# Second gathered tile per pass in the middle aggregation passes, with part of the low-half split of P moved from GpSimd to the Vector engine

A Trainium2 kernel in raw Bass, reviewed for correctness before it was run.

## The reference

~~~python
import numpy as np
import jax
import jax.numpy as jnp
def _softmax(x, axis=-1):
    return jax.nn.softmax(x, axis=axis)
def _gelu(x):
    return jax.nn.gelu(x, approximate=True)
def _silu(x):
    return jax.nn.silu(x)
def _sigmoid(x):
    return jax.nn.sigmoid(x)
def _layernorm(x, axis=-1, eps=1e-05):
    m = jnp.mean(x, axis=axis, keepdims=True)
    v = jnp.var(x, axis=axis, keepdims=True)
    return (x - m) / jnp.sqrt(v + eps)
def _scatter_add(tgt, idx, src, axis=0):
    return tgt.at[idx].add(src)
def _segment_sum(src, seg, n):
    return jax.ops.segment_sum(src, seg, n)
kernel_name = 'mk_xattn_seq_d2_seqx_r4_074207'
def setup_inputs(seed: int=0):
    np.random.seed(seed)
    _w = jnp.asarray
    def _rec_inputs():
        import jax
        import jax.numpy as jnp
        _rk = jax.random.key(seed)
        x = 0.0002279 + 0.9999 * jax.random.normal(jax.random.fold_in(_rk, 1), (2, 512, 1024), jnp.float32)
        _lenS = 512 - jax.random.randint(jax.random.fold_in(_rk, 7), (2,), 0, max(1, 512 // 4) + 1, jnp.int32)
        _lenS2 = 1024 - jax.random.randint(jax.random.fold_in(_rk, 8), (2,), 0, max(1, 1024 // 4) + 1, jnp.int32)
        _ctx_4096P = jax.random.normal(jax.random.fold_in(_rk, 11), (2, 16, 1024), jnp.float32)
        _ctx_4096c = jax.random.dirichlet(jax.random.fold_in(_rk, 511), 0.3 * jnp.ones((16,), jnp.float32), (2, 1024))
        _ctx_4096t = jnp.einsum('bsk,bkd->bsd', _ctx_4096c, _ctx_4096P)
        _ctx_4096t = _ctx_4096t * jax.lax.rsqrt(jnp.mean(jnp.square(_ctx_4096t)) + 1e-12) * 0.953939
        ctx_4096 = -0.000702761 + 1.00443 * (_ctx_4096t + 0.3 * jax.random.normal(jax.random.fold_in(_rk, 611), (2, 1024, 1024), jnp.float32))
        fside_BxSxS_0 = -0.000132966 + 0.0502041 * jax.random.normal(jax.random.fold_in(_rk, 12), (2, 512, 512), jnp.float32)
        return (x, ctx_4096, fside_BxSxS_0)
    x, ctx_4096, fside_BxSxS_0 = _rec_inputs()
    def _L0_xattn_setup():
        import jax, jax.numpy as jnp
        import numpy as np
        K = 8
        NUM_BLOCKS = 4
        SLOPE = 0.01
        def _lrelu(x):
            return jnp.where(x >= 0, x, SLOPE * x)
        def _knn_indices(xyz, k):
            sq = jnp.sum(xyz * xyz, axis=1)
            d2 = sq[:, :, None] + sq[:, None, :] - 2.0 * jnp.einsum('bdn,bdm->bnm', xyz, xyz)
            _, idx = jax.lax.top_k(-d2, k)
            return idx
        def _group_point(p, idx_t):
            return jnp.take_along_axis(p[:, :, None, :], idx_t, axis=3)
        key = jax.random.key(seed)
        k1, k2, k3, k4 = jax.random.split(key, 4)
        b, n, d = (4, 1024, 64)
        xyz = jax.random.normal(k1, (b, 3, n), dtype=jnp.float32)
        points = jax.random.normal(k2, (b, d, n), dtype=jnp.float32)
        w_center = jax.random.normal(k3, (NUM_BLOCKS, d, d), dtype=jnp.float32) * 0.05
        w_neighbor = jax.random.normal(k4, (NUM_BLOCKS, d, d), dtype=jnp.float32) * 0.05
        return {'xyz': xyz, 'points': points, 'w_center': w_center, 'w_neighbor': w_neighbor}
    _L0_xattn_all = _L0_xattn_setup()
    _L0_xattn_in = {k: v for k, v in _L0_xattn_all.items() if k in ()}
    del _L0_xattn_all
    def _L1_xattn_setup():
        import jax, jax.numpy as jnp
        import numpy as np
        B, N, C, K = (8, 1024, 64, 30)
        EPS_BN = 1e-05
        TINY = 1e-20
        def _knn(p, k):
            xx = jnp.sum(p * p, axis=1)
            pd = 2.0 * jnp.einsum('bdn,bdm->bnm', p, p) - xx[:, :, None] - xx[:, None, :]
            return jax.lax.top_k(pd, k)[1]
        def _bn(h, g, b):
            mu = jnp.mean(h, axis=(0, 1, 2), keepdims=True)
            var = jnp.var(h, axis=(0, 1, 2), keepdims=True)
            return (h - mu) * jax.lax.rsqrt(var + EPS_BN) * g + b
        def _forward(x_loc, x, W1, g1, b1, W2, g2, b2, W3, g3, b3, k):
            Bsz = x.shape[0]
            idx = _knn(x_loc, k)
            bidx = jnp.arange(Bsz)[:, None, None]
            pts = x_loc.transpose(0, 2, 1)
            rel = pts[bidx, idx] - pts[:, :, None, :]
            xr, yr, zr = (rel[..., 0], rel[..., 1], rel[..., 2])
            sxy2 = xr * xr + yr * yr
            r2 = sxy2 + zr * zr
            rho = jnp.sqrt(jnp.maximum(r2, TINY))
            sxy = jnp.sqrt(jnp.maximum(sxy2, TINY))
            deg_r = r2 < TINY
            deg_p = sxy2 < TINY
            theta = jnp.arctan2(jnp.where(deg_r, 0.0, zr), jnp.where(deg_r, 1.0, sxy))
            phi = jnp.arctan2(jnp.where(deg_p, 0.0, yr), jnp.where(deg_p, 1.0, xr))
            sph = jnp.stack([rho, theta, phi], axis=-1)
            feat = jnp.concatenate([sph, sph - jnp.mean(sph, axis=-1, keepdims=True)], axis=-1)
            lrelu = lambda h: jax.nn.leaky_relu(h, 0.2)
            h = lrelu(_bn(feat @ W1.T, g1, b1))
            h = lrelu(_bn(h @ W2.T, g2, b2))
            h = lrelu(_bn(h @ W3.T, g3, b3))
            att = jax.nn.softmax(h[..., 0], axis=-1)
            xk = x.transpose(0, 2, 1)[bidx, idx]
            agg = jnp.einsum('bnkc,bnk->bnc', xk, att)
            return x + agg.transpose(0, 2, 1)
        key = jax.random.key(seed)
        ks = jax.random.split(key, 12)
        return {'x_loc': jax.random.normal(ks[0], (B, 3, N), jnp.float32), 'x': jax.random.normal(ks[1], (B, C, N), jnp.float32), 'W1': jax.random.normal(ks[2], (6, 6), jnp.float32) * 0.4, 'g1': 1.0 + 0.1 * jax.random.normal(ks[3], (6,), jnp.float32), 'b1': 0.1 * jax.random.normal(ks[4], (6,), jnp.float32), 'W2': jax.random.normal(ks[5], (3, 6), jnp.float32) * 0.4, 'g2': 1.0 + 0.1 * jax.random.normal(ks[6], (3,), jnp.float32), 'b2': 0.1 * jax.random.normal(ks[7], (3,), jnp.float32), 'W3': jax.random.normal(ks[8], (1, 3), jnp.float32) * 0.4, 'g3': 1.0 + 0.1 * jax.random.normal(ks[9], (1,), jnp.float32), 'b3': 0.1 * jax.random.normal(ks[10], (1,), jnp.float32), 'k': K}
    _L1_xattn_all = _L1_xattn_setup()
    _L1_xattn_in = {k: v for k, v in _L1_xattn_all.items() if k in ('W1', 'g1', 'b1', 'W2', 'g2', 'b2', 'W3', 'g3', 'b3')}
    del _L1_xattn_all
    return {'x': x, 'ctx_4096': ctx_4096, 'fside_BxSxS_0': fside_BxSxS_0, 'L1_xattn_W1': _L1_xattn_in['W1'], 'L1_xattn_g1': _L1_xattn_in['g1'], 'L1_xattn_b1': _L1_xattn_in['b1'], 'L1_xattn_W2': _L1_xattn_in['W2'], 'L1_xattn_g2': _L1_xattn_in['g2'], 'L1_xattn_b2': _L1_xattn_in['b2'], 'L1_xattn_W3': _L1_xattn_in['W3'], 'L1_xattn_g3': _L1_xattn_in['g3'], 'L1_xattn_b3': _L1_xattn_in['b3']}
def reference(x, ctx_4096, fside_BxSxS_0, L1_xattn_W1, L1_xattn_g1, L1_xattn_b1, L1_xattn_W2, L1_xattn_g2, L1_xattn_b2, L1_xattn_W3, L1_xattn_g3, L1_xattn_b3):
    import jax
    import jax.numpy as jnp
    def _L0_xattn_ref(xyz, points, w_center, w_neighbor):
        import jax, jax.numpy as jnp
        import numpy as np
        K = 8
        NUM_BLOCKS = 4
        SLOPE = 0.01
        def _lrelu(x):
            return jnp.where(x >= 0, x, SLOPE * x)
        def _knn_indices(xyz, k):
            sq = jnp.sum(xyz * xyz, axis=1)
            d2 = sq[:, :, None] + sq[:, None, :] - 2.0 * jnp.einsum('bdn,bdm->bnm', xyz, xyz)
            _, idx = jax.lax.top_k(-d2, k)
            return idx
        def _group_point(p, idx_t):
            return jnp.take_along_axis(p[:, :, None, :], idx_t, axis=3)
        idx = _knn_indices(xyz, K)
        idx_t = jnp.transpose(idx, (0, 2, 1))[:, None, :, :]
        for i in range(NUM_BLOCKS):
            shortcut = points
            p = _lrelu(points)
            g = _group_point(p, idx_t)
            c = jnp.einsum('oi,bin->bon', w_center[i], p)
            gn = jnp.einsum('oi,bikn->bokn', w_neighbor[i], g)
            points = (c + gn.sum(axis=2)) / (K + 1.0) + shortcut
        return points
    def _L1_xattn_ref(x_loc, x, W1, g1, b1, W2, g2, b2, W3, g3, b3, k):
        import jax, jax.numpy as jnp
        import numpy as np
        B, N, C, K = (8, 1024, 64, 30)
        EPS_BN = 1e-05
        TINY = 1e-20
        def _knn(p, k):
            xx = jnp.sum(p * p, axis=1)
            pd = 2.0 * jnp.einsum('bdn,bdm->bnm', p, p) - xx[:, :, None] - xx[:, None, :]
            return jax.lax.top_k(pd, k)[1]
        def _bn(h, g, b):
            mu = jnp.mean(h, axis=(0, 1, 2), keepdims=True)
            var = jnp.var(h, axis=(0, 1, 2), keepdims=True)
            return (h - mu) * jax.lax.rsqrt(var + EPS_BN) * g + b
        def _forward(x_loc, x, W1, g1, b1, W2, g2, b2, W3, g3, b3, k):
            Bsz = x.shape[0]
            idx = _knn(x_loc, k)
            bidx = jnp.arange(Bsz)[:, None, None]
            pts = x_loc.transpose(0, 2, 1)
            rel = pts[bidx, idx] - pts[:, :, None, :]
            xr, yr, zr = (rel[..., 0], rel[..., 1], rel[..., 2])
            sxy2 = xr * xr + yr * yr
            r2 = sxy2 + zr * zr
            rho = jnp.sqrt(jnp.maximum(r2, TINY))
            sxy = jnp.sqrt(jnp.maximum(sxy2, TINY))
            deg_r = r2 < TINY
            deg_p = sxy2 < TINY
            theta = jnp.arctan2(jnp.where(deg_r, 0.0, zr), jnp.where(deg_r, 1.0, sxy))
            phi = jnp.arctan2(jnp.where(deg_p, 0.0, yr), jnp.where(deg_p, 1.0, xr))
            sph = jnp.stack([rho, theta, phi], axis=-1)
            feat = jnp.concatenate([sph, sph - jnp.mean(sph, axis=-1, keepdims=True)], axis=-1)
            lrelu = lambda h: jax.nn.leaky_relu(h, 0.2)
            h = lrelu(_bn(feat @ W1.T, g1, b1))
            h = lrelu(_bn(h @ W2.T, g2, b2))
            h = lrelu(_bn(h @ W3.T, g3, b3))
            att = jax.nn.softmax(h[..., 0], axis=-1)
            xk = x.transpose(0, 2, 1)[bidx, idx]
            agg = jnp.einsum('bnkc,bnk->bnc', xk, att)
            return x + agg.transpose(0, 2, 1)
        return _forward(x_loc, x, W1, g1, b1, W2, g2, b2, W3, g3, b3, k)
    x = _L0_xattn_ref(ctx_4096, x, fside_BxSxS_0, fside_BxSxS_0)
    x = _L1_xattn_ref(ctx_4096, x, L1_xattn_W1, L1_xattn_g1, L1_xattn_b1, L1_xattn_W2, L1_xattn_g2, L1_xattn_b2, L1_xattn_W3, L1_xattn_g3, L1_xattn_b3, 30)
    return x
_drawn_inputs = setup_inputs
def setup_inputs(seed=0):
    import zlib
    import numpy as np
    out = dict(_drawn_inputs(seed))
    spreads = {}
    factors = {}
    for name, (base, spread) in spreads.items():
        noise = np.random.default_rng([zlib.crc32(name.encode()), seed]).standard_normal(out[name].shape)
        drawn = base * np.exp(spread * noise) if base else spread * noise
        out[name] = jnp.asarray(drawn.astype(out[name].dtype))
    for name, factor in factors.items():
        out[name] = (out[name] * factor).astype(out[name].dtype)
    return out
~~~

## The kernel before

This version passed the check below.

Parts that the change does not touch are left out, as marked.

~~~python
from contextlib import ExitStack
import numpy as np
import concourse.bass as bass
from concourse import mybir
F32 = mybir.dt.float32
F32R = mybir.dt.float32r
BF16 = mybir.dt.bfloat16
U32 = mybir.dt.uint32
ALU = mybir.AluOpType
ACT = mybir.ActivationFunctionType
AX_X = mybir.AxisListType.X
P = 128
HALF = 512
K0 = 8
K1 = 30
KP = 32
BLOCKS = 4
SLOPE0 = 0.01
SLOPE1 = 0.2
EPS_BN = 1e-5
TINY = 1e-20
REMOVED = -1.0e38
PI = float(np.pi)
def build(nc, x, ctx, fside, W1, g1, b1, W2, g2, b2, W3, g3, b3, out):
    B, N, C = x.shape
    D = ctx.shape[1]
    CT = C // P
    KT = D // P
    NT = N // P
    TILES = B * NT
    NH = N // HALF
    AB = N // P
    CH = 4
    CHUNKS = TILES // CH
    ITS = B * BLOCKS
    GN = 8
    NG = P // GN
    NS = 6
    U = TILES * K1
    CUTS = (HALF, HALF, HALF, 704)
    PIECES = [((t * P, CUTS[t], 0), (CUTS[t], N, 1)) if t < 4 else ((min(t, 6) * P, N, 1),) for t in range(NT)]
    TURN_IN = {2: {(0, KT - 1): 1}, NT: {}}
    def pieces_done(T):
        return (T // NT) * sum(len(q) for q in PIECES) + sum(len(q) for q in PIECES[:T % NT + 1])
    MIRROR = [[r for r in (range(t + 1, 4), range(max(4, t + 1), NT)) if len(r)] for t in range(NT)]
    def mirrors_done(T):
        return (T // NT) * sum(len(q) for q in MIRROR) + sum(len(q) for q in MIRROR[:T % NT + 1])
    with ExitStack() as st:
        def sb(name, shape, dt):
            return st.enter_context(nc.sbuf_tensor(name, shape, dt))
        def sem(name):
            return st.enter_context(nc.semaphore(name))
        with nc.sbuf_tensor("p_first", [P, KT, N], F32) as p_first:
            pass
        pts_h = sb("pts_h", [P, KT, N], F32R)
        with nc.sbuf_tensor("p_second", [P, KT, N], F32) as p_second:
# ... lines 57 to 59 left out
        with nc.sbuf_tensor("scores0", [P, NT, N], F32) as scores0:
# ... lines 61 to 63 left out
        X = sb("X", [P, B, NT, C], F32)
        with nc.sbuf_tensor("w_raw", [P, 2, CT, C], F32) as w_raw:
# ... lines 66 to 89 left out
        p_d = [nc.dram_tensor(f"p_rows{i}", [N, C], F32, kind="Internal").ap() for i in range(B)]
        a_rows = nc.dram_tensor("a_rows", [CHUNKS, P, P], BF16, kind="Internal").ap()
        bank = [st.enter_context(nc.psum_tensor(f"bank{i}", [P, HALF], F32)) for i in range(6)]
        two = st.enter_context(nc.psum_tensor("bank67", [P, 2, HALF], F32))
# ... lines 94 to 97 left out
        SC = 4
# ... lines 99 to 104 left out
        diag_g = scratch[:, (SC + 1) * N:(SC + 2) * N]
        p_h, p_l = pts_h[:, :, 0:HALF], pts_l[:, :, 0:HALF]
        q_h, q_l = pts_h[:, :, HALF:N], pts_l[:, :, HALF:N]
        NB = 6
        KH = K1 // 2
# ... lines 110 to 120 left out
        l_tmp = scratch[:, 4864:4992]
        aT = more[:, 2, 0:HALF].bitcast(BF16).rearrange("p (n y) -> p n y", y=2)
        rT = scratch[:, 0:512].bitcast(BF16).rearrange("p (n y) -> p n y", y=2)
        att_q = more[:, 0:2, :].rearrange("p s n -> p (s n)").bitcast(BF16) \
            .rearrange("p (n i y) -> p n i y", i=4, y=2)
        GP = 2 * GN
        oa = [scratch[:, 512 + 1024 * i:1536 + 1024 * i].bitcast(BF16).rearrange("p (n a) -> p n a", n=GP)
              for i in range(2)]
        mv = [scratch[:, 2560 + 1024 * i:3584 + 1024 * i].bitcast(BF16)
              .rearrange("p (n i r) -> p n i r", n=GP, i=4) for i in range(2)]
        eq = [scratch[:, 5280 + 256 * i:5536 + 256 * i].bitcast(BF16).rearrange("p (n r) -> p n r", n=GP)
              for i in range(2)]
        iota_a = scratch[:, 4992:5056].bitcast(BF16)
        iota_k = scratch[:, 5056:5072].bitcast(BF16)
        att_flat = [nbr[i][:].rearrange("p m n -> p (m n)") for i in range(2)]
        att_T = [a.rearrange("p (h r t n) -> p h r t n", h=2, r=AB, t=CH) for a in att_flat]
        xT = [(p_h, p_l), (q_h, q_l)]
        AHEAD = 6
        def parts(n):
            m = n % NT
            if n < AHEAD:
                a = x_flat[:, 4 * N + n * HALF:4 * N + (n + 1) * HALF]
                return a, x_flat[:, 7 * N + n % 2 * HALF:7 * N + (n % 2 + 1) * HALF], a
            return p_first[:, m, 0:HALF], p_second[:, m, 0:HALF], p_second[:, m, 0:HALF]
        SUMS = {3: ((0,), (1,)), 4: ((0, 1),), 5: ((0, 1),), 6: ((0, 1),), 7: ((0,), (1,))}
        G_FIRST = min(SUMS)
        sums = [more[:, 3 - i // 2, i % 2 * HALF:(i % 2 + 1) * HALF] for i in range(4)]
        def gathered(it):
            return len(SUMS.get(it, ()))
        def tiles_gathered(it):
            return sum(gathered(i) for i in range(it))
        def landed(it, e, n):
            of = SUMS[it][e]
            i = of[n % len(of)]
            return i, sum(K0 // len(t) for q in SUMS if q < it for t in SUMS[q] if i in t) + n // len(of) + 1
        def own_landed(it, e):
            i = SUMS[it][e][0]
            return i, sum(t[0] == i for q in SUMS if q <= it for t in SUMS[q])
        def joined(it, e):
            return sum(len(t) > 1 for q in SUMS if q < it for t in SUMS[q]) + sum(len(t) > 1 for t in SUMS[it][:e + 1])
        def slots(a, n=1):
            return scratch[:, a * U:(a + n) * U]
        tmp = two[:, :, 0:U]
        def pair(a):
            return slots(a, 2).rearrange("p (h n) -> p h n", h=2)
        def bn_col(a, n):
            return bank[7][:, U + a:U + a + n]
        s_w = [sem(f"w{i}_loaded") for i in range(2)]
        s_stage = [sem(f"stage_loaded{i}") for i in range(KT)]
        s_prm = sem("params_loaded")
        s_const = sem("consts_ready")
        s_wh = sem("w_high_ready")
        s_wl = sem("w_low_ready")
        s_ph = sem("pts_high_ready")
        s_pl0 = sem("pts0_low_ready")
        s_pl1 = sem("pts1_low_ready")
        s_turn = sem("gram_block_turned")
        s_tc = sem("gram_block_mirrored")
        s_sq = sem("squares_ready")
# ... lines 180 to 182 left out
        s_g = sem("gram_ready")
        s_gc = sem("gram_copied")
        s_v = sem("scores_ready")
        s_v0 = sem("first_scores_ready")
        s_add = [sem(f"squares_added{i}") for i in range(2)]
        s_top = sem("topk_step")
        s_near = sem("nearest_removed")
        s_sel = sem("selection_done")
        s_adj = sem("adj_ready")
        s_diag = sem("adj_diagonal_ready")
        s_adjT = sem("adj_transposed")
        s_nbr = sem("nbr_ready")
        s_dg = sem("gram_diagonal_ready")
        s_x = [sem(f"x_loaded{i}") for i in range(4)]
        s_p32 = sem("p_ready")
        s_pr = sem("p_halves_ready")
        s_p0 = sem("p_high_ready")
        s_p1 = sem("p_low_ready")
        s_wm = sem("wp_done")
        s_qh = sem("q_high_ready")
        s_ql = sem("q_low_ready")
        s_m = sem("agg_done")
        s_pd = [sem(f"p_rows_stored{i}") for i in range(NT)]
        s_sum = [sem(f"rows_landed{i}") for i in range(4)]
        s_own = [sem(f"own_rows_copied{i}") for i in range(4)]
        s_join = sem("sums_joined")
        s_gt = sem("gathered_q_turned")
        s_gqh = sem("gathered_q_high_ready")
        s_gql = sem("gathered_q_low_ready")
        s_xu = sem("x_updated")
        s_link = sem("dve_link")
        s_af = sem("a_index_ready")
        s_aT = sem("a_index_transposed")
        s_ar = sem("a_row_ready")
        s_arow = sem("a_rows_stored")
        s_bc = [sem(f"a_broadcast{i}") for i in range(NB)]
        s_oh = sem("onehot_ready")
# ... lines 220 to 246 left out
        MLP = {e: n + 1 for n, e in enumerate(
            ("sqrt", "atan", "bn1s", "bn1a", "bn2s", "bn2a", "bn3s", "bn3a", "exp"))}
        DONE = {"sqrt": 1, "atan": 2, "bn1s": 3, "bn1a": 9, "bn2s": 10, "bn2a": 13, "bn3s": 14, "bn3a": 15,
                "exp": 16}
        STEPS = 3 * (KP // 8) - 1
        FIRST_STEPS = [(0, n) for n in range(8)] + [(T, n + 8 - 8 * T) for n in range(3) for T in (0, 1)] + [(1, 3), (1, 4)]
# ... lines 253 to 255 left out
        STEP_LIST = FIRST_STEPS[82:] + [q for n in range(6) for q in ((NT - 1, 5 + n), (NT + n % 2, n // 2))] \
            + [(T, n) for Q in range(NT + 2, TILES, 2) for n in range(3) for T in (Q, Q + 1)] \
            + [(T, n) for Q in range(NT, TILES, 2) for n in range(3, STEPS) for T in (Q, Q + 1)]
        FIRST_STEPS = FIRST_STEPS[:82]
        STEPS_AT = (2, 3, 2, 3, 2, 3, 2, 2, 2, 2, 1, 2, 2, 1, 2, 1)
        SEL_AT, done = {}, 0
        for g in range(16 * ITS):
            n = STEPS_AT[g % 16] + (5 if g == 0 else 0)
            if done < len(STEP_LIST):
                SEL_AT[g], done = STEP_LIST[done:done + n], done + n
        ADJ_AT = {3: (8, 9), 6: (10, 11), 9: (12, 13), 14: (14, 15)}
        W_AT = NT * 4
        ROWS_AT = {30: 0, 33: 1, 36: 2, 44: 3}
        TURN_AT = {g + (2 if c < CHUNKS - 1 else 1): c for g, c in ROWS_AT.items()}
        G0 = max(SEL_AT) + 1
        M0 = G0 + TILES + 2
        NET = [(0,), (1,), (2,), (3,), (4,), ((5, 0),), ((5, 1),), ((5, 2),), ((6, 0),), ((6, 1), (7, 0)), ((7, 1), (8, 0)),
# ... lines 273 to 275 left out
        def gathered_at(it, m):
            return m + 2 - (NT - gathered(it))
        def turned_bank(it, e):
            return bank[(2 * CT * it + 2 * CT - 3 + e) % 3]
        MIXED = (2, 3, 4, 5, 6, 7, 9, 10, 11, 13)
        FIRST_NEEDS = (1, 1, 2, 3, 4, 5, 8, 8, 9, 12)
        NET_AT = {M0 + i: items for i, items in enumerate(NET)}
        T0 = M0 + len(NET)
        S0 = T0 + 6
        S_END = 2 * (16 * ITS - S0)
        TAIL = 4
        block = st.enter_context(nc.Block())
        def tail_groups(i):
            c, t = i // CH, i % CH
            if c == 0:
                n = 2 * NG - S_END
                return range(S_END + n * t // CH // 2 * 2, S_END + n * (t + 1) // CH // 2 * 2)
            return range(NG * (c + 1) + TAIL * t, NG * (c + 1) + TAIL * (t + 1)) if c < CHUNKS - 1 else range(0)
        @block.sync
        def _(sp):
# ... lines 296 to 324 left out
            for i, (t0, t1) in enumerate(((0, 6), (6, 8))):
                sp.wait_ge(s_p1, AHEAD)
                sp.wait_ge(s_v, TILES - 2 if i else NT - 1)
                sp.dma_start(X[:, 1, t0:t1], x[1].rearrange("(t p) c -> p t c", p=P)[:, t0:t1]) \
# ... lines 329 to 335 left out
            def store_p(n):
                it, m = n // NT, n % NT
                sp.wait_ge(s_p32, n + 1)
                sp.dma_start(p_d[it % B][m * P:(m + 1) * P, :], p_second[:, m, 0:HALF]).then_inc(s_pd[m], 16)
                e = m - NT + gathered(it)
                if e >= 0:
                    if tiles_gathered(it):
                        sp.wait_ge(s_gt, tiles_gathered(it))
                    i, count = own_landed(it, e)
                    sp.dma_start(sums[i], p_second[:, m, 0:HALF]).then_inc(s_own[i], 16)
            STORE_AT = {3: range(3), 6: (3, 4), 8: (5,), 10: (6,), 12: (7,)}
            for c in range(CHUNKS):
# ... lines 348 to 375 left out
        def _(pool):
# ... lines 377 to 393 left out
            def low_part(k, hf):
                cols = slice(hf * HALF, (hf + 1) * HALF)
                pool.wait_ge(s_ph, KT + KT * hf + k + 1)
                pool.tensor_tensor(pts_l[:, k, cols], stage[k][:, cols], pts_h[:, k, cols].bitcast(F32),
                                   ALU.subtract).then_inc(s_pl1, 1)
            def add_norm(T):
                if T in (1, NT + 1):
# ... lines 401 to 417 left out
            def w_low(n):
                t, hi = n % CT, n // CT
                pool.wait_ge(s_wh, n + 1)
                pool.tensor_tensor(wT[:, 1 - hi, t, :], w_raw[:, 1 - hi, t, :], wT[:, hi, t, :].bitcast(F32),
                                   ALU.subtract).then_inc(s_wl, 1)
            def gram_diagonal(T):
                cols = slice((T - NT) * P, (T - NT + 1) * P)
# ... lines 425 to 448 left out
            def p_join(n):
                pool.wait_ge(s_pr, 2 * (n + 1))
                a, b, p = parts(n)
                pool.tensor_tensor(p, a, b, ALU.subtract).then_inc(s_p32, 1)
            def p_low(n):
                it, m = n // NT, n % NT
                pool.wait_ge(s_p0, n + 1)
                if it >= G_FIRST:
                    pool.wait_ge(s_pd[m], 16 * (it - G_FIRST + 1))
                    e = m - NT + gathered(it)
                    if e >= 0:
                        i, count = own_landed(it, e)
                        pool.wait_ge(s_own[i], 16 * count)
                pool.tensor_tensor(p_l[:, m, :], parts(n)[2], p_h[:, m, :].bitcast(F32), ALU.subtract).then_inc(s_p1, 1)
            diagonal(4)
            p_join(0)
# ... lines 465 to 475 left out
            for n in range(4):
                p_low(n)
            diagonal(6)
            gram_diagonal(11)
            p_low(4)
            p_low(5)
            gram_diagonal(12)
            p_join(6)
            p_join(7)
            gram_diagonal(13)
            gram_diagonal(14)
            p_low(6)
            gram_diagonal(15)
            p_low(7)
            diagonal(7)
            for T in range(NT + 1, 14):
                add_norm(T)
            def tables():
                pool.wait_ge(s_prm, 16 * (9 + 6 * B))
                pool.tensor_copy(tab_p[:, 0], tab[:]).then_inc(s_tab, 1)
                pool.wait_ge(s_tab, 1)
                pool.tensor_tensor(tab_rest[:], tab[:], tab_p[:, 0], ALU.subtract).then_inc(s_tab, 1)
                pool.wait_ge(s_tab, 2)
                pool.tensor_copy(tab_p[:, 1], tab_rest[:]).then_inc(s_tab, 1)
                pool.wait_ge(s_tab, 3)
                pool.tensor_tensor(tab_rest[:], tab_rest[:], tab_p[:, 1], ALU.subtract).then_inc(s_tab, 1)
                pool.wait_ge(s_tab, 4)
                pool.tensor_copy(tab_p[:, 2], tab_rest[:]).then_inc(s_tab, 1)
            def gather(it, e, n):
                T = it % B * NT + NT - gathered(it) + e
                i, count = landed(it, e, n)
                if n == 0:
                    pool.wait_ge(s_own[i], 16 * own_landed(it, e)[1])
                elif n < len(SUMS[it][e]):
                    if joined(it, e) > 1:
                        pool.wait_ge(s_join, joined(it, e) - 1)
                else:
                    pool.wait_ge(s_sum[i], 16 * (count - 1))
                first = i != SUMS[it][e][0] and n < len(SUMS[it][e])
                pool.indirect_dma_start(out=sums[i], out_offset=None, in_=p_d[it % B],
                                        in_offset=bass.IndirectOffsetOnAxis(ap=idx[:, T, n:n + 1], axis=0),
                                        compute_op=ALU.bypass if first else ALU.add).then_inc(s_sum[i], 16)
            def gathers(it):
                for m in range(NT):
                    pool.wait_ge(s_pd[m], 16 * (it - G_FIRST + 1))
                for n in range(K0):
                    for e in range(gathered(it)):
                        gather(it, e, n)
                for e in range(gathered(it)):
                    of = SUMS[it][e]
                    if len(of) > 1:
                        for n in range(K0 - len(of), K0):
                            i, count = landed(it, e, n)
                            pool.wait_ge(s_sum[i], 16 * count)
                        pool.tensor_tensor(sums[of[0]], sums[of[0]], sums[of[1]], ALU.add).then_inc(s_join, 1)
            for it in range(ITS):
                if it in SUMS:
                    gathers(it)
                for s_ in range(16):
                    g = 16 * it + s_
                    for T in ADJ_AT.get(g, ()):
                        diagonal(T)
                    if g == 3:
                        add_norm(14)
                        add_norm(15)
                    if g == 16:
                        tables()
                    if W_AT + 4 <= g < W_AT + 4 + CT:
                        w_low(CT + g - W_AT - 4)
                    if g == T0:
                        pool.wait_ge(s_att, 1)
                        pool.iota(iota_a, pattern=[[1, P]], base=0, channel_multiplier=0,
                                  allow_small_or_imprecise_dtypes=True).then_inc(s_iota, 1)
                        pool.iota(iota_k, pattern=[[1, KP]], base=0, channel_multiplier=0,
                                  allow_small_or_imprecise_dtypes=True).then_inc(s_iota, 1)
                    if s_ >= NT and it + 1 < ITS:
                        n = 2 * CT * (it + 1) + s_ - NT
                        p_join(n)
                        behind = 2 if it + 1 >= G_FIRST else 1
                        if n % NT >= behind:
                            p_low(n - behind)
                        if n % NT == NT - 1:
                            for k in range(n - behind + 1, n + 1):
                                p_low(k)
        @block.scalar
        def _(act):
            def w_high(n):
                t, hi = n % CT, n // CT
                act.wait_ge(s_w[hi], 16)
                act.copy(wT[:, hi, t, :], w_raw[:, 1 - hi, t, :]).then_inc(s_wh, 1)
            def high_part(k):
                act.wait_ge(s_stage[k], 16)
                act.copy(pts_h[:, k, :], stage[k]).then_inc(s_ph, 1)
            def high_half(k, hf):
                cols = slice(hf * HALF, (hf + 1) * HALF)
                if hf == 0:
                    act.wait_ge(s_stage[k], 32)
                    act.wait_ge(s_g, 4)
# ... lines 574 to 581 left out
            def norm_out(b):
                for hf in range(NH):
                    act.wait_ge(s_sqmm, NH * b + hf + 1)
                    act.wait_ge(s_v0, NH * b + hf + 1)
                    act.activation(sq_half[b][:, hf * HALF:(hf + 1) * HALF], bank[4 + hf][:], ACT.Copy,
                                   scale=-0.5 * P).then_inc(s_nsq, 1)
            def gram_out(T):
# ... lines 589 to 679 left out
            def p_high(n):
                act.wait_ge(s_p32, n + 1)
                if n and n % NT == 0:
                    act.wait_ge(s_m, 2 * CT * (n // NT))
                act.copy(p_h[:, n % NT, :], parts(n)[2]).then_inc(s_p0, 1)
            def q_high(g):
                it, j = g // (2 * CT), g % (2 * CT)
# ... lines 687 to 696 left out
            def a_row_out(c):
                act.wait_ge(s_aT, c + 1)
                if c:
                    act.wait_ge(s_arow, 16 * c)
                act.copy(a_row[:], bank[6][:, 384:HALF]).then_inc(s_ar, 1)
            def onehot_a(u):
                act.wait_ge(s_bc[u % NB], 16 * (u // NB + 1))
# ... lines 704 to 784 left out
            def columns():
                act.wait_ge(s_scT, 1)
                act.copy(aT, bank[6][:].unsqueeze(2).to_broadcast([P, HALF, 2])).then_inc(s_sct, 1)
                act.wait_ge(s_scT, 2)
                act.activation(rT, bank[7][:].unsqueeze(2).to_broadcast([P, HALF, 2]), ACT.Identity,
# ... lines 790 to 795 left out
            def spread_out(q):
                c = q // NG
                act.wait_ge(s_sc, q + 1)
                if q == 0:
                    act.wait_ge(s_m, 2 * CT * (ITS - 1))
                elif q == NG:
                    act.wait_ge(s_m, 2 * CT * ITS)
                elif q % NG == 0:
                    act.wait_ge(s_f, CH * (c - 1))
                act.copy(att_flat[c % 2].rearrange("p (x n) -> p x n", n=P)[:, :, (q % NG) * GN:(q % NG + 1) * GN],
                         bank[6 + q % 2][:].rearrange("p (n x) -> p x n", n=GN)).then_inc(s_scc, 1)
            def xT_high(n):
                if n == 0:
                    act.wait_ge(s_m, 2 * CT * ITS)
                    act.wait_ge(s_xu, NT * (ITS - 1))
                if n == NT:
                    act.wait_ge(s_xu, NT * ITS)
                act.copy(xT[n // NT][0][:, n % NT, :], X[:, n // NT, n % NT, :]).then_inc(s_xTh, 1)
            p_halves(0)
# ... lines 815 to 850 left out
            for it in range(ITS):
# ... lines 852 to 856 left out
                for m in range(NT):
                    if 16 * it + NT + m > S0:
                        spread_out(2 * (16 * it + NT + m - S0) - 2)
                    if it + 1 < ITS:
                        n = NT * (it + 1) + m
                        p_halves(n)
# ... lines 863 to 871 left out
            for i in range(CHUNKS * CT):
                if i < AB and len(tail_groups(i)) <= 2:
                    xT_high(AB + i)
                for n, q in enumerate(tail_groups(i)):
                    if n == 2 and i < AB:
                        xT_high(AB + i)
                    spread_out(q)
        @block.vector
        def _(dve):
# ... lines 881 to 885 left out
            def pts_low(k):
                dve.wait_ge(s_ph, k + 1)
                dve.tensor_tensor(pts_l[:, k, :], stage[k], pts_h[:, k, :].bitcast(F32),
                                  ALU.subtract).then_inc(s_pl0, 1)
            top_step = [0]
            after = {}
            def first_scores(b):
                dve.wait_ge(s_gc, pieces_done(b * NT))
                for hf in range(NH):
                    cols = slice(hf * HALF, (hf + 1) * HALF)
                    out = score[NT][:, cols] if b else score0[:, cols]
                    dve.wait_ge(s_sqmm, NH * b + hf + 1)
# ... lines 898 to 934 left out
            for k in range(KT):
                pts_low(k)
                if k >= 3 and k % 2:
                    dve.wait_ge(s_sq, k + 1)
                    if k > 3:
                        dve.wait_ge(s_add[1], k // 2 - 1)
                    dve.tensor_tensor(acc[1], acc[1], stage[k], ALU.add).then_inc(s_add[1], 1)
            first_scores(0)
            for step in FIRST_STEPS:
                select_step(*step)
            def q_low(g):
                j = g % (2 * CT)
                dve.wait_ge(s_qh, g + 1)
                w = HALF - (j // CT) * gathered(g // (2 * CT)) * P
                dve.tensor_tensor(q_l[:, j, 0:w], bank[g % 3][:, 0:w], q_h[:, j, 0:w].bitcast(F32),
                                  ALU.subtract).then_inc(s_ql, 1)
            def gathered_q_low(it, e):
                m = CT - gathered(it) + e
                dve.wait_ge(s_gqh, tiles_gathered(it) + e + 1)
                dve.tensor_tensor(q_l[:, CT:2 * CT, m * P:(m + 1) * P],
                                  turned_bank(it, e)[:].rearrange("p (t n) -> p t n", t=CT),
                                  q_h[:, CT:2 * CT, m * P:(m + 1) * P].bitcast(F32),
                                  ALU.subtract).then_inc(s_gql, 1)
            def x_update(g):
                dst = X[:, g // NT % B, g % NT, :]
                dve.wait_ge(s_wm, g + 1)
                dve.scalar_tensor_tensor(dst, bank[3 + g % 3][:], 1.0 / (K0 + 1.0), dst,
                                         ALU.mult, ALU.add).then_inc(s_xu, 1)
            def index_rows(c):
                src = idx[:, CH * c:CH * (c + 1), :].rearrange("p t k -> p (t k)")
                dve.wait_ge(s_sel, CH * (c + 1))
                if c:
                    dve.wait_ge(s_aT, c)
                link(dve.tensor_scalar(i_u, src, 3, None, ALU.logical_shift_right))
                link(dve.tensor_copy(a_f, i_u))
                link(dve.tensor_scalar(i_u, src, AB - 1, None, ALU.bitwise_and))
                dve.tensor_copy(r_all[:, CH * c:CH * (c + 1), :].rearrange("p t k -> p (t k)"), i_u) \
                    .then_inc(s_af, 1)
            def onehot_a(u):
                dve.wait_ge(s_bc[u % NB], 16 * (u // NB + 1))
                dve.tensor_scalar(bc[u % NB], bc[u % NB], part[:, 0:1], None, ALU.is_equal) \
                    .then_inc(s_oh, 1)
# ... lines 977 to 997 left out
            def mix(n, c, dst, src, w, first=True, last=True):
                acc = tmp[:, c % 2]
                for j, a in enumerate(src):
                    if j == 0 and first:
                        dve.wait_ge(s_first, n + 1)
                    elif j < len(src) - 1:
# ... lines 1004 to 1010 left out
            def bn_partial(first, n, some, last):
                for c in some:
                    link(dve.bn_stats(small[:, 6 * c:6 * c + 6], slots(first + c)))
                for c in some:
                    link(dve.bn_aggr(small[:, 40 + 2 * c:42 + 2 * c], small[:, 6 * c:6 * c + 6]))
                if not last:
                    return
                both = small[:, 40:40 + 2 * n].rearrange("p (c s) -> p s c", s=2)
                t = bn_col(18, n)
# ... lines 1020 to 1023 left out
            def bn_variance(layer, n):
# ... lines 1025 to 1027 left out
                tt(t, mean, stat[:, 16:16 + n], ALU.mult)
                tt(stat[:, 34:34 + n], ex2, t, ALU.subtract)
                dve.tensor_scalar(stat[:, 34:34 + n], stat[:, 34:34 + n], EPS_BN, None,
                                  ALU.add).then_inc(s_mlp, 1)
            def bn_coefficients(n, gain, bias, ev):
# ... lines 1033 to 1042 left out
                dve.tensor_tensor(stat[:, 58:58 + n], prm[:, bias:bias + n], t,
                                  ALU.subtract).then_inc(s_mlp, 1)
            def leaky(first, n, ev, left=0, step=0):
                dve.wait_ge(s_act, DONE[ev] - left)
                h = slots(first, n)
                if not step:
                    stt(h, h, SLOPE1, h, ALU.mult, ALU.max)
                    return
                dve.scalar_tensor_tensor(h, h, SLOPE1, h, ALU.mult, ALU.max).then_inc(s_mix, 1)
                dve.wait_ge(s_mix, step)
            own_k = own[:].unsqueeze(3).to_broadcast([P, 3, TILES, K1])
            def grid(a):
                return slots(a).rearrange("p (t k) -> p t k", t=TILES)
            def network(n):
                Y, Xa, M, A, big = pair(0), pair(2), pair(4), pair(6), pair(8)
                S, R, Q = tmp[:, 0], tmp[:, 1], slots(5)
                if n == 0:
                    tt(grid(0), grid(0), own_k[:, 0], ALU.subtract)
                    tt(grid(1), grid(1), own_k[:, 1], ALU.subtract)
                    tt(grid(3), grid(2), own_k[:, 2], ALU.subtract)
# ... lines 1063 to 1154 left out
                if n == 47:
                    leaky(0, 1, "bn3a")
                    link(dve.tensor_reduce(small[:, 0:TILES], grid(0), AX_X, ALU.max))
                    dve.tensor_tensor(grid(0), grid(0), small[:, 0:TILES].unsqueeze(2)
                                      .to_broadcast([P, TILES, K1]), ALU.subtract).then_inc(s_mlp, 1)
                if n == 48:
                    dve.wait_ge(s_act, DONE["exp"])
# ... lines 1162 to 1172 left out
            def att_parts(c):
# ... lines 1174 to 1176 left out
                def twice(a):
                    return a.unsqueeze(2).to_broadcast([P, P, 2])
                link(dve.tensor_copy(att_q[:, cols, 0], twice(h)))
                link(dve.tensor_tensor(att_q[:, cols, 2], twice(h), att_q[:, cols, 0], ALU.subtract))
                link(dve.tensor_tensor(l_tmp, bank[6][:, cols], h, ALU.subtract))
                link(dve.tensor_copy(att_q[:, cols, 1], twice(l_tmp)))
                dve.tensor_tensor(att_q[:, cols, 3], twice(l_tmp), att_q[:, cols, 1],
                                  ALU.subtract).then_inc(s_attq, 1)
            def onehots(h):
                n0 = GP * h
# ... lines 1187 to 1192 left out
                def against(out, col, row, m):
                    return dve.tensor_tensor(
                        out.rearrange("p n (x y) -> p n x y", y=2),
                        col[:, n0:n0 + GP].unsqueeze(2).to_broadcast([P, GP, m // 2, 2]),
# ... lines 1197 to 1206 left out
            def xT_low(n):
                dve.wait_ge(s_xTh, n + 1)
                hi, lo = xT[n // NT]
                dve.tensor_tensor(lo[:, n % NT, :], X[:, n // NT, n % NT, :], hi[:, n % NT, :].bitcast(F32),
                                  ALU.subtract).then_inc(s_xTl, 1)
            def side(g):
                for T, n in SEL_AT.get(g, ()):
# ... lines 1214 to 1222 left out
                    network(m)
                if g == T0 - 1:
                    index_columns()
                if g == T0 + 3:
                    for c in range(CHUNKS):
                        att_parts(c)
                if g >= S0:
                    onehots(g - S0)
                if g > 16 * ITS - AB:
                    xT_low(g - 16 * ITS + AB - 1)
            for it in range(ITS):
                for j in range(2 * CT):
                    side(16 * it + j)
                    q_low(2 * CT * it + j)
                for m in range(NT):
                    side(16 * it + NT + m)
                    if 0 <= gathered_at(it, m) < gathered(it):
                        gathered_q_low(it, gathered_at(it, m))
                    x_update(NT * it + m)
            def result(i):
                dst = X[:, i // NT, i % NT, :]
                dve.wait_ge(s_f, i + 1)
                if i < TILES - 1:
                    dve.tensor_tensor(dst, bank[i % 3][:], dst, ALU.add).then_inc(s_fo, 1)
                    return
                for hf in range(2):
                    cols = slice(hf * C // 2, (hf + 1) * C // 2)
                    dve.wait_ge(s_f, TILES + hf)
                    dve.tensor_tensor(dst[:, cols], bank[(0, 3)[hf]][:, cols], dst[:, cols], ALU.add).then_inc(s_fo, 1)
            xT_low(AB - 1)
            for i in range(CHUNKS * CT):
                for n, q in enumerate(tail_groups(i)):
                    if q % 2 == 0:
                        onehots(q // 2)
                    if n == 1 and i:
                        result(i - 1)
                    if n == 3 and i < AB:
                        xT_low(AB + i)
                if i and len(tail_groups(i)) <= 1:
                    result(i - 1)
                if i < AB and len(tail_groups(i)) <= 3:
                    xT_low(AB + i)
            result(CHUNKS * CT - 1)
        @block.tensor
        def _(pe):
            def norms(b):
# ... lines 1269 to 1272 left out
                for hf in range(NH):
# ... lines 1274 to 1276 left out
                    for i, a in enumerate(sums):
                        mm = pe.matmul(bank[4 + hf][:], mean_mat[:], a[:, hf * HALF:(hf + 1) * HALF],
                                       start=(i == 0), stop=(i == len(sums) - 1))
                    mm.then_inc(s_sqmm, 1)
# ... lines 1281 to 1296 left out
            def ready(k, c0):
                pe.wait_ge(s_pl1, (0 if c0 < HALF else KT) + k + 1)
            def product(T, k, c0, c1, o):
                t = T % NT
# ... lines 1301 to 1303 left out
                pe.matmul(o, pts_h[:, k, rows], pts_l[:, k, cols], start=False, stop=False)
                return pe.matmul(o, pts_l[:, k, rows], pts_h[:, k, cols], start=False, stop=(k == KT - 1))
            def first_grams():
                def row_block(T, k):
# ... lines 1308 to 1360 left out
            gram(13)
            gram(14)
            gram(15)
            adj_turn(6)
            norms(1)
            def aggregate(g, units=1):
                it, j = g // (2 * CT), g % (2 * CT)
                b, hf = it % B, j // CT
                w = HALF - hf * gathered(it) * P
                if it < B and j % CT == 0:
                    pe.wait_ge(s_nbr, NT * it + NT // 2 * (hf + 1))
                for u in range(g, g + units):
                    if u >= 3:
                        pe.wait_ge(s_ql, u - 2)
                    else:
                        pe.wait_ge(s_gc, pieces_done((10, 14, 11)[u]))
                for m in range(NT):
                    if j == 0:
                        pe.wait_ge(s_p1, NT * it + m + 1)
                    for u in range(g, g + units):
                        t = u % CT
                        for part_, p in enumerate((p_h, p_l)):
                            mm = pe.matmul(bank[u % 3][:, 0:w], p[:, m, t * P:(t + 1) * P],
                                           nbr[b][:, m, hf * HALF:hf * HALF + w],
                                           start=(m == 0 and part_ == 0), stop=(m == NT - 1 and part_ == 1))
                        if m == NT - 1:
                            mm.then_inc(s_m, 1)
            def wp(g):
                it, m = g // NT, g % NT
                hf, cols = m // CT, slice(m % CT * P, (m % CT + 1) * P)
                hi = 0 if it < 2 else 1
                if m % CT == 0:
                    pe.wait_ge(s_ql, 2 * CT * it + CT * (hf + 1))
                if g in (0, 2 * NT):
                    pe.wait_ge(s_wl, CT if g == 0 else 2 * CT)
                if g >= 3:
                    pe.wait_ge(s_xu, g - 2)
# ... lines 1398 to 1410 left out
            def turn_gathered(it, e):
                of = SUMS[it][e]
                if len(of) > 1:
                    pe.wait_ge(s_join, joined(it, e))
                else:
                    i, count = landed(it, e, K0 - 1)
# ... lines 1417 to 1422 left out
            def turn_a(c):
# ... lines 1424 to 1426 left out
                else:
                    pe.wait_ge(s_nbr, TILES)
                pe.transpose(bank[6][:, 384:HALF], a_f, ident[:]).then_inc(s_aT, 1)
            def lookup(u):
                pe.wait_ge(s_ohs if u % 2 else s_oh, u // 2 + 1)
# ... lines 1432 to 1552 left out
_INS = ["x", "ctx_4096", "fside_BxSxS_0", "L1_xattn_W1", "L1_xattn_g1", "L1_xattn_b1", "L1_xattn_W2",
        "L1_xattn_g2", "L1_xattn_b2", "L1_xattn_W3", "L1_xattn_g3", "L1_xattn_b3"]
def kernel(**inputs):
# ... lines 1556 to 1559 left out
    for name in _INS:
# ... lines 1561 to 1563 left out
        args.append(nc.dram_tensor(f"in_{name}", a.shape, mybir.dt.from_np(a.dtype), kind="ExternalInput").ap())
    shape = arrays["in_x"].shape
    out = nc.dram_tensor("out_dram", shape, F32, kind="ExternalOutput").ap()
# ... lines 1567 to 1570 left out
~~~

## The change

Passes 4, 5 and 6 now take two of their eight row tiles by indirect gather instead of one, each summed in two buffers that GpSimd joins, so the aggregation matmuls of the second half shrink to 256 columns. To relieve GpSimd, the low halves of P tiles 0, 2 and 4 in passes 5 to 7 are computed by the Vector engine and counted on a semaphore of their own, `s_p1v`. The wait before the second buffer's first gather now covers only the joins of earlier passes, and the aggregation picks the right semaphore and count for each tile.

~~~diff
--- before.py
+++ after.py
@@ -141,9 +141,9 @@
             if n < AHEAD:
                 a = x_flat[:, 4 * N + n * HALF:4 * N + (n + 1) * HALF]
                 return a, x_flat[:, 7 * N + n % 2 * HALF:7 * N + (n % 2 + 1) * HALF], a
             return p_first[:, m, 0:HALF], p_second[:, m, 0:HALF], p_second[:, m, 0:HALF]
-        SUMS = {3: ((0,), (1,)), 4: ((0, 1),), 5: ((0, 1),), 6: ((0, 1),), 7: ((0,), (1,))}
+        SUMS = {3: ((0,), (1,)), 4: ((0, 1), (2, 3)), 5: ((0, 1), (2, 3)), 6: ((0, 1), (2, 3)), 7: ((0,), (1,))}
         G_FIRST = min(SUMS)
         sums = [more[:, 3 - i // 2, i % 2 * HALF:(i % 2 + 1) * HALF] for i in range(4)]
         def gathered(it):
             return len(SUMS.get(it, ()))
@@ -157,8 +157,13 @@
             i = SUMS[it][e][0]
             return i, sum(t[0] == i for q in SUMS if q <= it for t in SUMS[q])
         def joined(it, e):
             return sum(len(t) > 1 for q in SUMS if q < it for t in SUMS[q]) + sum(len(t) > 1 for t in SUMS[it][:e + 1])
+        def by_vector(n):
+            return n // NT in LOW_PASSES and n % NT in (0, 2, 4)
+        def lows_done(n):
+            return sum(by_vector(k) == by_vector(n) for k in range(n + 1))
+        LOW_PASSES = range(5, ITS)
         def slots(a, n=1):
             return scratch[:, a * U:(a + n) * U]
         tmp = two[:, :, 0:U]
         def pair(a):
@@ -197,8 +202,9 @@
         s_p32 = sem("p_ready")
         s_pr = sem("p_halves_ready")
         s_p0 = sem("p_high_ready")
         s_p1 = sem("p_low_ready")
+        s_p1v = sem("p_low_by_vector_ready")
         s_wm = sem("wp_done")
         s_qh = sem("q_high_ready")
         s_ql = sem("q_low_ready")
         s_m = sem("agg_done")
@@ -506,10 +512,10 @@
                 i, count = landed(it, e, n)
                 if n == 0:
                     pool.wait_ge(s_own[i], 16 * own_landed(it, e)[1])
                 elif n < len(SUMS[it][e]):
-                    if joined(it, e) > 1:
-                        pool.wait_ge(s_join, joined(it, e) - 1)
+                    if joined(it, -1):
+                        pool.wait_ge(s_join, joined(it, -1))
                 else:
                     pool.wait_ge(s_sum[i], 16 * (count - 1))
                 first = i != SUMS[it][e][0] and n < len(SUMS[it][e])
                 pool.indirect_dma_start(out=sums[i], out_offset=None, in_=p_d[it % B],
@@ -551,9 +557,9 @@
                     if s_ >= NT and it + 1 < ITS:
                         n = 2 * CT * (it + 1) + s_ - NT
                         p_join(n)
                         behind = 2 if it + 1 >= G_FIRST else 1
-                        if n % NT >= behind:
+                        if n % NT >= behind and not by_vector(n - behind):
                             p_low(n - behind)
                         if n % NT == NT - 1:
                             for k in range(n - behind + 1, n + 1):
                                 p_low(k)
@@ -954,8 +960,14 @@
                 dve.tensor_tensor(q_l[:, CT:2 * CT, m * P:(m + 1) * P],
                                   turned_bank(it, e)[:].rearrange("p (t n) -> p t n", t=CT),
                                   q_h[:, CT:2 * CT, m * P:(m + 1) * P].bitcast(F32),
                                   ALU.subtract).then_inc(s_gql, 1)
+            def p_low(n):
+                it, m = n // NT, n % NT
+                dve.wait_ge(s_p0, n + 1)
+                dve.wait_ge(s_pd[m], 16 * (it - G_FIRST + 1))
+                dve.tensor_tensor(p_l[:, m, :], p_second[:, m, 0:HALF], p_h[:, m, :].bitcast(F32),
+                                  ALU.subtract).then_inc(s_p1v, 1)
             def x_update(g):
                 dst = X[:, g // NT % B, g % NT, :]
                 dve.wait_ge(s_wm, g + 1)
                 dve.scalar_tensor_tensor(dst, bank[3 + g % 3][:], 1.0 / (K0 + 1.0), dst,
@@ -1237,8 +1249,10 @@
                 for m in range(NT):
                     side(16 * it + NT + m)
                     if 0 <= gathered_at(it, m) < gathered(it):
                         gathered_q_low(it, gathered_at(it, m))
+                    if m >= 2 and it + 1 < ITS and by_vector(NT * (it + 1) + m - 2):
+                        p_low(NT * (it + 1) + m - 2)
                     x_update(NT * it + m)
             def result(i):
                 dst = X[:, i // NT, i % NT, :]
                 dve.wait_ge(s_f, i + 1)
@@ -1375,9 +1389,9 @@
                     else:
                         pe.wait_ge(s_gc, pieces_done((10, 14, 11)[u]))
                 for m in range(NT):
                     if j == 0:
-                        pe.wait_ge(s_p1, NT * it + m + 1)
+                        pe.wait_ge(s_p1v if by_vector(NT * it + m) else s_p1, lows_done(NT * it + m))
                     for u in range(g, g + units):
                         t = u % CT
                         for part_, p in enumerate((p_h, p_l)):
                             mm = pe.matmul(bank[u % 3][:, 0:w], p[:, m, t * P:(t + 1) * P],
~~~

## The check

The check is the build for the chip, then a run in the instruction-level simulator with its race detector on. The run must end, and the outputs must be finite and agree with the reference within bounds. The ways it can end:

A. it passes
B. a data race: two accesses to the same memory (SBUF, PSUM or DRAM) that nothing orders, a PSUM bank conflict among them
C. a semaphore race: a wait that different increments can meet, or an increment or clear that is not ordered with a wait and can change what the wait sees
D. deadlock or hang: instructions wait on each other for ever, whether the build finds the cycle, the simulator stops, or the run times out
E. NaN or inf turns up in an output or on the way
F. wrong values: finite, but they differ from the reference by more than the check allows
G. a read of memory that was never written or still holds another tile's data, or an access out of bounds
H. the build refuses the kernel: no space, an operand or instruction that the hardware rules do not allow, or a check of the builder such as low-precision accumulation
I. the chip stops the program with an error

## The review, before the run

**Join and gather counts.** Joins total 2, 4 and 6 after passes 4, 5 and 6. `joined(it, -1)` slices `[:0]`, so it gives 0, 2 and 4: earlier passes only. The old `joined(it, e) - 1` would have asked for this pass's first join when e=1, before that join is issued, and GpSimd would have stuck. The new wait removes that. `turn_gathered` waits for 1,2 / 3,4 / 5,6, all reached. `landed` gives four DMAs per buffer per pass in passes 4 to 6. Each accumulate waits for the previous one on its buffer, so no two of them share a semaphore in flight.

**Reuse of sums.**
- `sums[0]` and `sums[2]`: the own-row copy waits `s_gt` ≥ 2, 4, 6 (8 in pass 7), which means every earlier turn is done.
- `sums[3]`: its bypass gather waits for the earlier joins.
- `sums[1]` in pass 4 has no join to wait for, but GpSimd has already waited `s_own[0]`, whose DMA followed `s_gt` ≥ 2 and so both pass-3 turns.
- `sums[1]` in pass 7 is covered by `s_gt` ≥ 8.

**Low halves.** With `behind` = 2, GpSimd does tiles 1, 3, 5, then 6 and 7. Vector does 0, 2, 4 at m = 2, 4, 6. No tile is missed or done twice, and both orders ascend. `lows_done(40)` is 1 on `s_p1v` and `lows_done(41)` is 41 on `s_p1`, matching the increments. The other visible `s_p1` wait, `sp.wait_ge(s_p1, AHEAD)`, is early and unaffected.

**Order around the Vector `p_low`.** `s_p0` ≥ n+1 carries `s_p32` (the join finished) and, through tile 0's `s_m` wait, the end of the previous pass's reads of `p_l`. If `p_l` overlays `p_second`, the store to DRAM must finish first; the `s_pd[m]` wait does that with count `it - G_FIRST + 1`. Own-row copies read only tiles 6 and 7, which stay on GpSimd with their `s_own` wait. The next pass's `p_halves` follows `q_high`, hence `s_m`, hence the matmul that waited on `s_p1v`. All operands start at partition 0, and the op matches the existing `q_low`.

**Deadlock.** At slot m Vector waits for tile m-2 of the next pass: act's `p_high`, GpSimd's `p_join`, and sp's store of tile 0, 2 or 4. None of those stores has an `s_gt` wait of its own; only tiles 6 and 7 do, and theirs ask only for turns of earlier passes. GpSimd's `s_att` wait at T0 needs Vector's earlier side work and cannot close a cycle with a tile two slots back.

**Banks and widths.** `turned_bank` uses (8it+5)%3 and (8it+6)%3; passes 3 and 7 already ran with two gathered tiles. The widths in `aggregate` and `q_low` both follow `gathered(it)`. The products are the same sums in fp32, so numerics do not worsen.

**Least trusted place.** `sums[2]` is `more[:, 2, 0:HALF]`, the bytes of `aT`. Selection ends at g=43, so G0=44, M0=62 and T0=62+len(NET). Pass 6 turns its second tile near g=109. The tail arithmetic wants S0 of roughly 112 to 120, so T0 is roughly 106 to 114. If `columns()` runs on act after its copy of the turned tile, `s_gt` orders it. Only a T0 at the low end would race. Leaving pass 7 on buffers 0 and 1 keeps that region free there. The opposite end, earlier users of `more[:, 2]`, is covered by `s_gt` ≥ 2 if PE's last lookups precede the pass-3 turns, which M0=62 suggests.

Chances: A 71%, B 11%, C 2%, D 9%, E 1%, F 3%, G 1%, H 1%, I 1%.
Forecast: A

## The result

The version passed the check. It also gave the right result on a Trainium2 chip.

## An earlier try

An earlier version of this change deadlocked:

~~~text
DeadlockException: Deadlock detected!
simulate(): machine quiescent with 5 timeline(s) still parked — deadlock:
  core 0 I-1821: parked on SemWait { wait: SyncWait { sync_type: semaphore, id: 141, ant_name: Some("p_ready"), wait_mode: sem_ge_imm, wait_value: Some(41), wait_reg: None }, receive_overhead_ns: 4 }
  core 0 I-220: parked on SemWait { wait: SyncWait { sync_type: semaphore, id: 141, ant_name: Some("p_ready"), wait_mode: sem_ge_imm, wait_value: Some(41), wait_reg: None }, receive_overhead_ns: 0 }
  core 0 I-3165: parked on SemWait { wait: SyncWait { sync_type: semaphore, id: 143, ant_name: Some("p_high_ready"), wait_mode: sem_ge_imm, wait_value: Some(41), wait_reg: None }, receive_overhead_ns: 11 }
  core 0 I-7485: parked on SemWait { wait: SyncWait { sync_type: semaphore, id: 166, ant_name: Some("sums_joined"), wait_mode: sem_ge_imm, wait_value: Some(1), wait_reg: None }, receive_overhead_ns: 12 }
  core 0 I-780: parked on SemWait { wait: SyncWait { sync_type: semaphore, id: 166, ant_name: Some("sums_joined"), wait_mode: sem_ge_imm, wait_value: Some(1), wait_reg: None }, receive_overhead_ns: 8 }
  Core 0: PL waits for an instruction of its own.
[cut]
~~~

From that version to this one:

~~~diff
--- before.py
+++ after.py
@@ -507,20 +507,20 @@
                 pool.tensor_tensor(tab_rest[:], tab_rest[:], tab_p[:, 1], ALU.subtract).then_inc(s_tab, 1)
                 pool.wait_ge(s_tab, 4)
                 pool.tensor_copy(tab_p[:, 2], tab_rest[:]).then_inc(s_tab, 1)
             def gather(it, e, n):
                 T = it % B * NT + NT - gathered(it) + e
                 i, count = landed(it, e, n)
                 if n == 0:
                     pool.wait_ge(s_own[i], 16 * own_landed(it, e)[1])
                 elif n < len(SUMS[it][e]):
-                    if joined(it, e) > 1:
-                        pool.wait_ge(s_join, joined(it, e) - 1)
+                    if joined(it, -1):
+                        pool.wait_ge(s_join, joined(it, -1))
                 else:
                     pool.wait_ge(s_sum[i], 16 * (count - 1))
                 first = i != SUMS[it][e][0] and n < len(SUMS[it][e])
                 pool.indirect_dma_start(out=sums[i], out_offset=None, in_=p_d[it % B],
                                         in_offset=bass.IndirectOffsetOnAxis(ap=idx[:, T, n:n + 1], axis=0),
                                         compute_op=ALU.bypass if first else ALU.add).then_inc(s_sum[i], 16)
             def gathers(it):
                 for m in range(NT):
                     pool.wait_ge(s_pd[m], 16 * (it - G_FIRST + 1))
~~~

## Which parts matter

Each of these was run through the same check:

- the change without its part at lines 1241 to 1379 (from `x_update(NT * it + m)`) of the kernel before: read memory that it had not written, or went out of bounds ("RuntimeError: Attempt to read data for sbuf tensor pts_l (id: 9) accessed memory that's potentially conflicting with /   - p_second (line 56, ")

## Why

**The join wait.** The earlier try decides this. It kept `pool.wait_ge(s_join, joined(it, e) - 1)`. In pass 4, `joined(4, 1)` is 2, so at n = 1, e = 1 GpSimd waited for `s_join` ≥ 1. The first join is issued by GpSimd itself, in the last loop of `gathers(4)`, after all the gathers. The waiter stands first in one queue and the holder stands behind it. The tool says the same: "PL waits for an instruction of its own".

The other parked waits follow. `p_join(40)` stands behind `gathers(4)` in GpSimd's code, at s_ = 8 of it = 4. So `p_ready` ≥ 41 (wanted by `store_p(40)` and the scalar engine's `p_high(40)`) never comes, nor does the `p_high_ready` ≥ 41 that Vector's `p_low(40)` wants. The second wait on `sums_joined` ≥ 1 fits `turn_gathered(4, 0)`, since `joined(4, 0)` is 1. The log does not name the engines of those four; the semaphores and values point to them.

The final version asks for `joined(it, -1)`. The slice `[:0]` is empty, so the values are 0, 2 and 4 for passes 4, 5 and 6: every join of earlier passes and none of this one. That is also the order needed, since an earlier join reads `sums[1]` or `sums[3]` and the bypass gather overwrites it.

**The first passes over a buffer.** In pass 4 there is no join wait. GpSimd has already waited at n = 0 on `s_own[0]` and `s_own[2]`, whose copies follow `sp.wait_ge(s_gt, tiles_gathered(it))` with value 2. Both turns of pass 3 are then done, so `sums[1]` is free. For pass 7 the value is 8.

**The low halves.** GpSimd skips tiles 0, 2 and 4 of passes 5 to 7, and Vector does them at m = 2, 4, 6. Pass 5 gives `s_p1v` 1, 2, 3 for n = 40, 42, 44, and `s_p1` 41, 42, 43, 44, 45 for n = 41, 43, 45, 46, 47. `lows_done` yields exactly these numbers, and both engines work in ascending order, so no wait is met by another tile's increment.

The run with a part left out shows the stake. That part holds both Vector's call of `p_low` and the tensor engine's new wait. Without it nobody writes `p_l` for tile 0 of pass 5, and the old wait is `s_p1` ≥ 41. GpSimd's `p_low(41)` supplies that 41, so by this count the matmul goes ahead on bytes last written as `p_second`. The run ended with a read of `pts_l` "potentially conflicting with" `p_second`; the printed text does not name the tile. Because both pieces went together, it does not isolate the wait. Keeping Vector's call with the old wait was not run.

**Overwriting `p_second`.** That message also shows that `pts_l` shares memory with `p_second`. Vector's `p_low` may therefore destroy the rows a store is still reading. `dve.wait_ge(s_pd[m], 16 * (it - G_FIRST + 1))` holds it back. It needs no `s_own` wait, because own-row copies are made only from tiles 6 and 7. Dropping the `s_pd` wait was not run.

**What is not settled.** `sums[2]` and `sums[3]` newly use `more[:, 2]`. `aT` later takes the bytes of `sums[2]`, and what orders it after the last turn of `sums[2]` lies in lines left out. The pass says that the race detector found nothing; it does not show the ordering line.

## On a chip

The Trainium skill's page "DMA: Bandwidth & Descriptors" says that an accumulating DMA reads its destination and writes it later, and that another write landing in between is lost. The code answers this with `pool.wait_ge(s_sum[i], 16 * (count - 1))` before each later accumulate into a buffer. The result on a Trainium2 chip was right, which is evidence from that run and not a proof for every timing.

## The review in hindsight

The forecast was right, and the deciding step is the first one: "would have asked for this pass's first join when e=1, before that join is issued, and GpSimd would have stuck". The earlier try hung in just that way. The recount "`lows_done(40)` is 1 on `s_p1v` and `lows_done(41)` is 41 on `s_p1`" is the other step that carries weight. The condition "If `p_l` overlays `p_second`" is now settled: the tool message of the run with a part left out shows that they share memory, so the `s_pd` wait has a real purpose.

One line needs care: "`sums[3]`: its bypass gather waits for the earlier joins" says nothing about pass 4, where there are no earlier joins, `joined(4, -1)` is 0 and no wait is emitted. The review takes up that case only in its last paragraph, where it leaves earlier users of `more[:, 2]` to `s_gt` ≥ 2; the same `s_own` waits at n = 0 carry that to this gather. The doubt over `more[:, 2]` and `aT` was fair, and the code printed still does not close it except by the run.

## What to carry to other kernels

When a table gains a second entry per pass, recompute every wait whose value is derived from that table, and check that the increment it asks for is not issued later on the same engine: here `joined(it, e) - 1` became a wait for the engine's own future. When work is split between two engines, move the producer, the skip and the consumer's wait together, and count each semaphore tile by tile. An old total can be reached by another tile's increment while the bytes in question still belong to an earlier tensor.
